# A change to a kernel

A Trainium2 kernel in raw Bass. Each change is traced through the code before it is run; then its result is given, and at the end why.

## The inputs

From the reference program:

~~~python
kernel_name = 'mk_rec_standalone_d1_rec_r8_d56f49'
~~~

The reference program's inputs, by name, type and shape:

~~~text
r_feature_vals: float32 [1024, 39]
r_feature_ids: int32 [1024, 39]
L0_rec_emb: float32 [125000, 16]
L0_rec_bias_emb: float32 [125000, 1]
L0_rec_cin_W0: float32 [200, 1521]
L0_rec_cin_b0: float32 [200]
L0_rec_cin_W1: float32 [200, 3900]
L0_rec_cin_b1: float32 [200]
L0_rec_cin_W2: float32 [200, 3900]
L0_rec_cin_b2: float32 [200]
L0_rec_dnn_W0: float32 [400, 624]
L0_rec_dnn_b0: float32 [400]
L0_rec_dnn_W1: float32 [400, 400]
L0_rec_dnn_b1: float32 [400]
L0_rec_fc_W: float32 [1, 800]
L0_rec_fc_b: float32 [1]
~~~

## The kernel

This version passes the check below.

~~~python
from contextlib import ExitStack
import concourse.bass as bass
from concourse import mybir
P = 128
BATCH = 1024
FIELDS = 39
DIM = 16
VOCAB = 125000
EMB_COLS = DIM + 1
OUTS = 200
HID = 100
DNN = 400
TILES = BATCH // P
CHUNKS = TILES * DIM
SHIFTS = FIELDS // 2 + 1
PAIRS = SHIFTS * FIELDS
X_ROW = FIELDS + SHIFTS - 1
K_LAYER = [PAIRS, HID * FIELDS, HID * FIELDS]
KT = [-(-(k + 1) // P) for k in K_LAYER]
KT0 = [0, KT[0], KT[0] + KT[1]]
KT_ALL = sum(KT)
COL0 = [P * k for k in KT0]
QUARTER = 32
H_QUARTER = 22
H_PLAIN = HID - 4 * H_QUARTER
K_PLAIN = H_PLAIN * FIELDS
KT_PLAIN = -(-(K_PLAIN + 1) // P)
KT_QUARTERED = -(-(H_QUARTER * FIELDS) // QUARTER)
Q_COLS = QUARTER * KT_QUARTERED
GROUP = 4
GROUPS = [-(-k // GROUP) for k in KT]
RING = 3
PIECES = [1, 5, 5]
HSPLIT = [-(-(2 * GROUP * QUARTER * j) // FIELDS) for j in range(4)] + [H_QUARTER]
GROUPS_Q = GROUPS[1] - 1
assert KT_PLAIN == GROUP and KT_PLAIN + KT_QUARTERED == KT[1] == KT[2]
DENSE_K = [FIELDS * DIM, DNN]
ROWS = [[P] * k for k in KT] + [[min(P, k - t) for t in range(0, k, P)] for k in DENSE_K]
GROUPS += [-(-len(ROWS[job]) // GROUP) for job in (3, 4)]
FIRST, SECOND = 3, 4
DKT = len(ROWS[FIRST]) + len(ROWS[SECOND])
STAGE = 1000
STAGES = 8
F32 = mybir.dt.float32
F32R = mybir.dt.float32r
I32 = mybir.dt.int32
ALU = mybir.AluOpType
ACT = mybir.ActivationFunctionType
AX_X = mybir.AxisListType.X
PRO = GROUPS[0]
STEP = sum(GROUPS[0:3])
LAST = CHUNKS - 1
DENSE_STEP = GROUPS[FIRST] + GROUPS[SECOND]
CIN_GROUPS = STEP * CHUNKS
def first_group(i):
    return PRO + GROUPS[1] + GROUPS[0] + STEP * (i - 1)
def dense_group(i):
    return CIN_GROUPS + GROUPS[FIRST] + DENSE_STEP * (i - 1)
def groups_of(job, c):
    return [(job, c, q) for q in range(GROUPS[job])]
def step_groups(i):
    return groups_of(0, i + 1) + groups_of(1, i) + groups_of(2, i - 1)
def dense_groups(i):
    return groups_of(FIRST, i) + groups_of(SECOND, i - 1)
def group_tiles(job, q):
    return range(GROUP * q, min(GROUP * q + GROUP, len(ROWS[job])))
def group_parts(job, q):
    parts = []
    for t in group_tiles(job, q):
        at = (t % GROUP) * P
        if parts and parts[-1][0] == ROWS[job][t]:
            parts[-1] = (parts[-1][0], slice(parts[-1][1].start, at + P))
        else:
            parts.append((ROWS[job][t], slice(at, at + P)))
    return parts
def quartered(job, q):
    return job in (1, 2) and q > 0
def start_groups():
    return groups_of(0, 0) + groups_of(0, 1) + groups_of(1, 0)
def is_first(c):
    return isinstance(c, int) and c == 0
def tail_groups():
    return groups_of(1, LAST) + groups_of(2, LAST - 1) + groups_of(2, LAST) + groups_of(FIRST, 0) + dense_groups(1)
def rec_kernel(nc, x_store, vals, ids, table, w0_ab, w0_ba, w1, w2, d0, d0_b, d1, d1_b, fc_w, fc_b, out):
    with ExitStack() as ctx:
        def sb(name, shape, dt):
            return ctx.enter_context(nc.sbuf_tensor(name, shape, dt))
        def sem(name):
            return ctx.enter_context(nc.semaphore(name))
        W = sb("W", [P, KT_ALL * 2 * OUTS], F32R)
        prods = sb("prods", [P, KT_ALL * P], F32)
        xhi = sb("xhi", [P, RING, GROUP * P], F32R)
        xlo = sb("xlo", [P, RING, GROUP * P], F32R)
        xin = sb("xin", [P, 2 * DIM * X_ROW], F32)
        xq = sb("xq", [P, 2, 4, DIM * FIELDS], F32)
        raw = sb("raw", [P, FIELDS * EMB_COLS], F32)
        val = sb("val", [P, TILES * FIELDS], F32)
        idi = sb("idi", [P, TILES * FIELDS], I32)
        idf = sb("idf", [P, TILES * FIELDS], F32)
        neg = sb("neg", [P, TILES * FIELDS], F32)
        idx = sb("idx", [P, FIELDS], I32)
        fbias = sb("fbias", [P, TILES * FIELDS], F32)
        ident = sb("ident", [P, P], F32)
        fcw = sb("fcw", [P, 2 * OUTS + DNN], F32)
        fcb = sb("fcb", [P, 1], F32)
        acc_lo = sb("acc_lo", [P, 3, OUTS], F32)
        acc_sum = sb("acc_sum", [P, 3, OUTS], F32)
        h = [sb("h1", [P, HID], F32), sb("h2", [P, HID], F32)]
        hq = [sb("h1q", [P, 4, H_QUARTER], F32), sb("h2q", [P, 4, H_QUARTER], F32)]
        spent = sb("spent", [P, 3, OUTS], F32)
        part = sb("part", [P, 3 * CHUNKS], F32)
        dense_part = sb("dense_part", [P, TILES], F32)
        sums = sb("sums", [P, 4 * TILES], F32)
        total = sb("total", [P, 3 * TILES], F32)
        score = sb("score", [P, TILES], F32)
        n0, n1 = len(ROWS[FIRST]) * DNN, len(ROWS[SECOND]) * DNN
        raw_d0 = prods[:, 0:n0].rearrange("p (k o) -> p k o", o=DNN)
        raw_d1 = prods[:, n0:n0 + n1].rearrange("p (k o) -> p k o", o=DNN)
        dense_bias = prods[:, n0 + n1:n0 + n1 + 2 * DNN]
        dense_w = W[:, 0:DKT * 2 * DNN].rearrange("p (k two o) -> p k two o", two=2, o=DNN)
        assert n0 + n1 + 2 * DNN <= COL0[2] and DKT * 2 * DNN <= KT0[2] * 2 * OUTS
        dense_x = raw[:, 0:DENSE_K[0]]
        at = COL0[2]
        dense_sum = [prods[:, at:at + DNN], prods[:, at + DNN:at + 2 * DNN]]
        dense_h = prods[:, at + 2 * DNN:at + 3 * DNN]
        dense_spent = prods[:, at + 3 * DNN:at + 4 * DNN]
        def quartered_products(layer):
            at = COL0[layer] + KT_PLAIN * P
            return prods[:, at:at + 4 * Q_COLS].rearrange("p (q c) -> p q c", q=4)
        turn = [ctx.enter_context(nc.psum_tensor(f"turn{r}", [P, GROUP * P], F32)) for r in range(RING)]
        acc = [ctx.enter_context(nc.psum_tensor(f"acc{n}", [P, 512], F32)) for n in range(3)]
        s_small = sem("small_loaded")
        s_fc = sem("fc_loaded")
        s_stage = [sem(f"staged{n}") for n in range(STAGES)]
        s_wsum = sem("w0_summed")
        s_whi = sem("weights_high")
        s_wlo = sem("weights_low")
        s_pad = sem("pads_set")
        s_ident = sem("ident_set")
        s_ids = sem("ids_step")
        s_mark = sem("pool_waited")
        s_idx = sem("idx_copied")
        s_gather = sem("rows_gathered")
        s_xin = sem("inputs_scaled")
        s_xstore = sem("inputs_stored")
        s_xq = sem("inputs_quartered")
        s_prod = [sem(f"products{n}") for n in range(3)]
        s_turn = [sem(f"turned{n}") for n in range(5)]
        s_turnq = [None, sem("turned_quartered1"), sem("turned_quartered2")]
        s_xhi = sem("x_high")
        s_xlo = sem("x_low")
        s_mm = sem("group_multiplied")
        s_acclo = [sem(f"acc_low_copied{n}") for n in range(3)]
        s_acc = [sem(f"acc_summed{n}") for n in range(5)]
        s_h = [sem("h1_ready"), sem("h2_ready")]
        s_hq = [sem("h1_quartered"), sem("h2_quartered")]
        s_dot = [sem(f"fc_dotted{n}") for n in range(3)]
        s_draw = sem("dense_raw_loaded")
        s_dwhi = sem("dense_weights_high")
        s_dwlo = sem("dense_weights_low")
        s_dx = sem("dense_x_copied")
        s_dh = sem("dense_hidden")
        s_ddot = sem("dense_dotted")
        s_fin = sem("final_step")
        s_out = sem("output_stored")
        block = ctx.enter_context(nc.Block())
        per = STAGE // OUTS
        pieces = []
        for layer, src in ((0, w0_ab), (1, w1), (2, w2)):
            for t in range(0, KT[layer], per):
                n = min(per, KT[layer] - t)
                pieces.append((src, t, KT0[layer] + t, n, "first" if layer == 0 else "whole"))
                if layer == 0:
                    pieces.append((w0_ba, t, KT0[layer] + t, n, "second"))
        splits = [i for i, p in enumerate(pieces) if p[4] != "first"]
        def staged(i):
            return prods[:, STAGE * (i % STAGES):STAGE * (i % STAGES) + pieces[i][3] * OUTS]
        def splits_before_reuse(i):
            old = i - STAGES + (pieces[i - STAGES][4] == "first")
            return sum(1 for k in splits if k <= old)
        def split_source(i):
            return staged(i - 1 if pieces[i][4] == "second" else i).rearrange("p (k o) -> p k o", o=OUTS)
        def weight_half(i, half):
            _, _, k0, n, _ = pieces[i]
            return W[:, k0 * 2 * OUTS:(k0 + n) * 2 * OUTS].rearrange(
                "p (k two o) -> p k two o", two=2, o=OUTS)[:, :, half, :]
        @block.sync
        def _(sp):
            sp.dma_start(idi[:], ids.rearrange("(p t) m -> p (t m)", p=P)).then_inc(s_small, 16)
            sp.dma_start(val[:], vals.rearrange("(p t) m -> p (t m)", p=P)).then_inc(s_small, 16)
            for i, (src, t, k0, n, kind) in enumerate(pieces):
                if i >= STAGES:
                    sp.wait_ge(s_wlo, splits_before_reuse(i))
                sp.dma_start(staged(i).rearrange("p (k o) -> p k o", k=n),
                             src[:, t:t + n, :]).then_inc(s_stage[i % STAGES], 16)
            sp.dma_start(fcw[:], fc_w.partition_broadcast(P)).then_inc(s_fc, 16)
            sp.dma_start(fcb[:], fc_b.partition_broadcast(P)).then_inc(s_fc, 16)
            def quarter_inputs(tile, reuse):
                sp.wait_ge(s_xin, 3 * tile + 3)
                if reuse:
                    sp.wait_ge(s_prod[2], (tile - 1) * (PIECES[2] * DIM))
                sp.dma_start(x_store[bass.ds(tile * P, P), :].rearrange("p (d m) -> p d m", m=FIELDS),
                             xin[:, bass.ds((tile % 2) * (DIM * X_ROW), DIM * X_ROW)].rearrange(
                                 "p (d x) -> p d x", x=X_ROW)[:, :, 0:FIELDS]).then_inc(s_xstore, 16)
                sp.wait_ge(s_xstore, 16 * tile + 16)
                for i in range(4):
                    sp.dma_start(xq[QUARTER * i:QUARTER * (i + 1), bass.ds(tile % 2, 1), :, :].squeeze(1),
                                 x_store[bass.ds(tile * P, P), :].rearrange(
                                     "(q s) x -> s q x", q=4)).then_inc(s_xq, 16)
            quarter_inputs(0, False)
            quarter_inputs(1, False)
            with sp.Fori(2, TILES) as tile:
                quarter_inputs(tile, True)
            sp.wait_ge(s_turn[0], GROUPS[0] * CHUNKS)
            sp.wait_ge(s_turn[1], CHUNKS)
            sp.wait_ge(s_turnq[1], GROUPS_Q * CHUNKS)
            sp.dma_start(raw_d0, d0).then_inc(s_draw, 16)
            sp.dma_start(raw_d1, d1).then_inc(s_draw, 16)
            sp.dma_start(dense_bias[:, 0:DNN], d0_b.partition_broadcast(P)).then_inc(s_draw, 16)
            sp.dma_start(dense_bias[:, DNN:2 * DNN], d1_b.partition_broadcast(P)).then_inc(s_draw, 16)
            def load_dense(tile):
                sp.dma_start(dense_x, x_store[bass.ds(tile * P, P), :]).then_inc(s_dx, 16)
            load_dense(0)
            with sp.Fori(1, TILES) as tile:
                sp.wait_ge(s_turn[FIRST], GROUPS[FIRST] * tile)
                load_dense(tile)
            sp.wait_ge(s_fin, 6)
            sp.dma_start(out.rearrange("(p t) -> p t", p=P), score[:]).then_inc(s_out, 16)
            sp.wait_ge(s_out, 16)
        @block.gpsimd
        def _(pool):
            def waited():
                pool.sem_inc(s_mark, 1)
            def copy_idx(tile):
                nc.gpsimd.tensor_copy(idx[:], idi[:, bass.ds(tile * FIELDS, FIELDS)]).then_inc(s_idx, 1)
                pool.wait_ge(s_idx, tile + 1)
                waited()
            def gather(m):
                nc.gpsimd.indirect_dma_start(
                    out=raw[:, m * EMB_COLS:(m + 1) * EMB_COLS], out_offset=None, in_=table,
                    in_offset=bass.IndirectOffsetOnAxis(ap=idx[:, m:m + 1], axis=0)).then_inc(s_gather, 16)
            def scale(tile):
                pool.wait_ge(s_gather, tile * (16 * FIELDS) + 16 * FIELDS)
                waited()
                rows = raw[:].rearrange("p (m d) -> p d m", d=EMB_COLS)
                v = val[:, bass.ds(tile * FIELDS, FIELDS)]
                x = xin[:, bass.ds((tile % 2) * (DIM * X_ROW), DIM * X_ROW)].rearrange("p (d x) -> p d x", x=X_ROW)
                more = X_ROW - FIELDS
                nc.gpsimd.tensor_tensor(x[:, :, 0:FIELDS], rows[:, 0:DIM, :],
                                        v.unsqueeze(1).broadcast_to([P, DIM, FIELDS]), ALU.mult).then_inc(s_xin, 1)
                nc.gpsimd.tensor_tensor(x[:, :, FIELDS:X_ROW], rows[:, 0:DIM, 0:more],
                                        v[:, 0:more].unsqueeze(1).broadcast_to([P, DIM, more]),
                                        ALU.mult).then_inc(s_xin, 1)
                nc.gpsimd.tensor_tensor(fbias[:, bass.ds(tile * FIELDS, FIELDS)], rows[:, DIM, :], v,
                                        ALU.mult).then_inc(s_xin, 1)
                pool.wait_ge(s_xin, 3 * tile + 3)
                waited()
            def product0(c, tile, d, reuse):
                if reuse:
                    pool.wait_ge(s_turn[0], GROUPS[0] * c)
                    waited()
                x = xin[:, bass.ds((tile % 2) * (DIM * X_ROW) + d * X_ROW, X_ROW)]
                wrapped = bass.AP(tensor=x.tensor, offset=x.offset, ap=[list(x.ap[0]), [1, SHIFTS], [1, FIELDS]])
                nc.gpsimd.tensor_tensor(
                    prods[:, 0:PAIRS].rearrange("p (s a) -> p s a", a=FIELDS),
                    x[:, 0:FIELDS].unsqueeze(1).broadcast_to([P, SHIFTS, FIELDS]), wrapped,
                    ALU.mult).then_inc(s_prod[0], 1)
            def product(layer, c, tile, d, reuse):
                pool.wait_ge(s_h[layer - 1], c + 1)
                if reuse:
                    pool.wait_ge(s_turn[layer], c)
                waited()
                x = xin[:, bass.ds((tile % 2) * (DIM * X_ROW) + d * X_ROW, FIELDS)]
                nc.gpsimd.tensor_tensor(
                    prods[:, COL0[layer]:COL0[layer] + K_PLAIN].rearrange("p (h m) -> p h m", m=FIELDS),
                    h[layer - 1][:, HID - H_PLAIN:HID].unsqueeze(2).broadcast_to([P, H_PLAIN, FIELDS]),
                    x.unsqueeze(1).broadcast_to([P, H_PLAIN, FIELDS]), ALU.mult).then_inc(s_prod[layer], 1)
                pool.wait_ge(s_hq[layer - 1], 4 * c + 4)
                waited()
                out = quartered_products(layer)
                x = xq[:].rearrange("p t q x -> p (t q) x")
                x = x[:, bass.ds((tile % 2) * 4, 4), bass.ds(d * FIELDS, FIELDS)]
                for j in range(4):
                    a, b = HSPLIT[j], HSPLIT[j + 1]
                    if reuse:
                        last = min(2 * j + 3, GROUPS_Q)
                        pool.wait_ge(s_turnq[layer], GROUPS_Q * (c - 1) + last)
                        waited()
                    nc.gpsimd.tensor_tensor(
                        out[:, :, a * FIELDS:b * FIELDS].rearrange("p q (h m) -> p q h m", m=FIELDS),
                        hq[layer - 1][:, :, a:b].unsqueeze(3).broadcast_to([P, 4, b - a, FIELDS]),
                        x.unsqueeze(2).broadcast_to([P, 4, b - a, FIELDS]), ALU.mult).then_inc(s_prod[layer], 1)
            def step(k, m):
                def chunk(m):
                    return k * DIM + m, k + m // DIM, m % DIM
                product0(*chunk(m + 1), True)
                product(1, *chunk(m), True)
                product(2, *chunk(m - 1), True)
            nc.gpsimd.memset(ident[:], 0.0).then_inc(s_ident, 1)
            pool.wait_ge(s_ident, 1)
            nc.gpsimd.affine_select(out=ident[:], in_=ident[:], compare_op=ALU.not_equal, fill=1.0, base=0,
                                    pattern=[[-1, P]], channel_multiplier=1).then_inc(s_ident, 1)
            pool.wait_ge(s_ids, 4)
            copy_idx(0)
            for m in range(FIELDS):
                gather(m)
            pool.wait_ge(s_small, 32)
            scale(0)
            pool.wait_ge(s_pad, 1)
            product0(0, 0, 0, False)
            product0(1, 0, 1, True)
            pool.wait_ge(s_xq, 64)
            product(1, 0, 0, 0, False)
            product0(2, 0, 2, True)
            product(1, 1, 0, 1, True)
            product(2, 0, 0, 0, False)
            with pool.Fori(0, TILES - 1) as k:
                copy_idx(k + 1)
                for j in range(DIM):
                    for m in range(4 * j, min(4 * j + 4, FIELDS)):
                        gather(m)
                    if j == 11:
                        pool.wait_ge(s_xq, 64 * k + 64)
                        scale(k + 1)
                    if j == 14:
                        pool.wait_ge(s_xq, 64 * k + 128)
                    step(k, j + 2)
            with pool.Fori(2, DIM - 1) as d:
                t = TILES - 1
                product0(d + (t * DIM + 1), t, d + 1, True)
                product(1, d + t * DIM, t, d, True)
                product(2, d + (t * DIM - 1), t, d - 1, True)
            product(1, LAST, TILES - 1, DIM - 1, True)
            product(2, LAST - 1, TILES - 1, DIM - 2, True)
            product(2, LAST, TILES - 1, DIM - 1, True)
        @block.tensor
        def _(pe):
            def turn_group(n, slot, job, c, q):
                if not (isinstance(n, int) and n < RING):
                    pe.wait_ge(s_xlo, n - (RING - 1))
                if job == 0:
                    pe.wait_ge(s_prod[0], c + 1)
                elif job < 3:
                    pe.wait_ge(s_prod[job], PIECES[job] * c + 1)
                elif job == FIRST:
                    pe.wait_ge(s_dx, 16 * c + 16)
                else:
                    pe.wait_ge(s_dh, c + 1)
                src = prods[:, COL0[job]:COL0[job] + P * KT[job]] if job < 3 else dense_x if job == FIRST else dense_h
                for t in group_tiles(job, q):
                    rows, at = ROWS[job][t], (t % GROUP) * P
                    mm = pe.transpose(turn[slot][0:rows, at:at + P], src[:, t * P:t * P + rows], ident[:])
                mm.then_inc(s_turn[job], 1)
            def multiply_group(n, slot, job, c, q):
                pe.wait_ge(s_xlo, n + 1)
                bank = acc[job] if job < 3 else acc[job - 3]
                if q == 0 and not is_first(c):
                    pe.wait_ge(s_acc[job], c)
                elif q == 0 and job >= 3:
                    pe.wait_ge(s_acc[job - 3], CHUNKS)
                    pe.wait_ge(s_dwlo, 2)
                for t in group_tiles(job, q):
                    rows, at = ROWS[job][t], (t % GROUP) * P
                    hi, lo = xhi[0:rows, slot, at:at + P], xlo[0:rows, slot, at:at + P]
                    end = t == len(ROWS[job]) - 1
                    if job < 3:
                        w = W[:, (KT0[job] + t) * 2 * OUTS:(KT0[job] + t + 1) * 2 * OUTS]
                        pe.matmul(bank[:, 0:2 * OUTS], hi, w, start=(t == 0), stop=end, skip_group_check=True)
                        mm = pe.matmul(bank[:, 0:OUTS], lo, w[:, 0:OUTS], start=False, stop=end,
                                       skip_group_check=True)
                    else:
                        k = t if job == FIRST else len(ROWS[FIRST]) + t
                        whi, wlo = dense_w[0:rows, k, 0, :], dense_w[0:rows, k, 1, :]
                        pe.matmul(bank[:, 0:DNN], hi, whi, start=(t == 0), stop=False)
                        pe.matmul(bank[:, 0:DNN], hi, wlo, start=False, stop=False)
                        mm = pe.matmul(bank[:, 0:DNN], lo, whi, start=False, stop=end)
                mm.then_inc(s_mm, 1)
            def run(n0, slot0, groups, ahead, fresh=False):
                if fresh:
                    for g in range(min(2, len(groups))):
                        turn_group(n0 + g, (slot0 + g) % RING, *groups[g])
                following = groups + ahead
                for g in range(len(groups)):
                    if g + 2 < len(following) and not quartered(following[g + 2][0], following[g + 2][2]):
                        turn_group(n0 + (g + 2), (slot0 + g + 2) % RING, *following[g + 2])
                    multiply_group(n0 + g, (slot0 + g) % RING, *groups[g])
            pe.wait_ge(s_ident, 2)
            pe.wait_ge(s_pad, 1)
            run(0, 0, start_groups(), step_groups(1)[:2], fresh=True)
            run(first_group(1), 0, step_groups(1), step_groups(2)[:2])
            with pe.Fori(2, LAST - 1) as i:
                run(first_group(i), 0, step_groups(i), step_groups(i + 1)[:2])
            run(first_group(LAST - 1), 0, step_groups(LAST - 1), tail_groups()[:2])
            run(first_group(LAST), 0, tail_groups(), dense_groups(2)[:2])
            with pe.Fori(2, TILES - 1) as i:
                run(dense_group(i), 2, dense_groups(i), dense_groups(i + 1)[:2])
            run(dense_group(TILES - 1), 2, dense_groups(TILES - 1), [])
            run(dense_group(TILES), 2, groups_of(SECOND, TILES - 1), [], fresh=True)
        @block.scalar
        def _(act):
            for s, i in enumerate(splits):
                if pieces[i][4] == "second":
                    act.wait_ge(s_wsum, s + 1)
                else:
                    act.wait_ge(s_stage[i % STAGES], 16 * (i // STAGES + 1))
                nc.scalar.activation(weight_half(i, 0), split_source(i), ACT.Copy).then_inc(s_whi, 1)
            def high(n, slot, job, c, q):
                if quartered(job, q):
                    act.wait_ge(s_turnq[job], GROUPS_Q * c + q)
                elif job in (1, 2):
                    act.wait_ge(s_turn[job], c + 1)
                else:
                    act.wait_ge(s_turn[job], GROUPS[job] * c + (q + 1))
                if not (isinstance(n, int) and n < RING):
                    act.wait_ge(s_mm, n - (RING - 1))
                for rows, cols in group_parts(job, q):
                    op = nc.scalar.activation(xhi[0:rows, slot, cols], turn[slot][0:rows, cols], ACT.Copy)
                op.then_inc(s_xhi, 1)
            def low_copy(layer, c, n_last):
                act.wait_ge(s_mm, n_last + 1)
                if not is_first(c):
                    act.wait_ge(s_acc[layer], c)
                nc.scalar.activation(acc_lo[:, layer, :], acc[layer][:, OUTS:2 * OUTS],
                                     ACT.Copy).then_inc(s_acclo[layer], 1)
            def relu(layer, c):
                act.wait_ge(s_acc[layer], c + 1)
                if not is_first(c):
                    act.wait_ge(s_prod[layer + 1], PIECES[layer + 1] * (c - 1) + 1)
                nc.scalar.activation(h[layer][:], acc_sum[:, layer, 0:HID], ACT.Relu).then_inc(s_h[layer], 1)
            def quarter(layer, c, i):
                act.wait_ge(s_acc[layer], c + 1)
                if not is_first(c):
                    act.wait_ge(s_prod[layer + 1], PIECES[layer + 1] * c)
                for q in range(4):
                    op = nc.scalar.activation(
                        hq[layer][QUARTER * i:QUARTER * (i + 1), q, :],
                        acc_sum[QUARTER * q:QUARTER * (q + 1), layer, H_QUARTER * i:H_QUARTER * (i + 1)], ACT.Relu)
                op.then_inc(s_hq[layer], 1)
            def dense_relu(tile):
                act.wait_ge(s_acc[FIRST], tile + 1)
                if not is_first(tile):
                    act.wait_ge(s_turn[SECOND], tile)
                nc.scalar.activation(dense_h, dense_sum[0], ACT.Relu).then_inc(s_dh, 1)
            def dense_split(n, src, k0):
                act.wait_ge(s_draw, 64)
                act.wait_ge(s_mm, first_group(LAST) + GROUPS[1])
                nc.scalar.activation(dense_w[:, k0:k0 + n, 0, :], src, ACT.Copy).then_inc(s_dwhi, 1)
            def run(n0, slot0, groups, then):
                for g in range(len(groups)):
                    high(n0 + g, (slot0 + g) % RING, *groups[g])
                    for what in then.get(g, ()):
                        what()
            run(0, 0, start_groups(), {
                1: [lambda: low_copy(0, 0, 1), lambda: relu(0, 0)] + [lambda i=i: quarter(0, 0, i) for i in range(4)],
                5: [lambda: low_copy(0, 1, 3), lambda: relu(0, 1)],
                11: [lambda i=i: quarter(0, 1, i) for i in range(4)]})
            def step(i, n, second=False):
                then = {g: [] for g in range(STEP)}
                if second:
                    then[1] += [lambda: low_copy(1, i - 1, n - 1)]
                    then[2] += [lambda: relu(1, i - 1)]
                else:
                    then[1] += [lambda: low_copy(2, i - 2, n - 1)]
                for k in range(4):
                    then[k + 2 * second] += [lambda k=k: quarter(1, i - 1, k)]
                    then[k + 9] += [lambda k=k: quarter(0, i + 1, k)]
                then[3] += [lambda: low_copy(0, i + 1, n + 1)]
                then[5] += [lambda: relu(0, i + 1)]
                then[11] += [lambda: low_copy(1, i, n + 9)]
                then[13] += [lambda: relu(1, i)]
                run(n, 0, step_groups(i), then)
            step(1, first_group(1), second=True)
            with act.Fori(2, LAST - 1) as i:
                step(i, first_group(i))
            step(LAST - 1, first_group(LAST - 1))
            n = first_group(LAST)
            run(n, 0, tail_groups(), {
                0: [lambda: quarter(1, LAST - 1, 0)],
                1: [lambda: low_copy(2, LAST - 2, n - 1), lambda: quarter(1, LAST - 1, 1)],
                2: [lambda: quarter(1, LAST - 1, 2)],
                3: [lambda: quarter(1, LAST - 1, 3)],
                9: [lambda: low_copy(1, LAST, n + 7)],
                10: [lambda: relu(1, LAST)],
                11: [lambda: quarter(1, LAST, 0), lambda: quarter(1, LAST, 1)],
                12: [lambda: quarter(1, LAST, 2), lambda: quarter(1, LAST, 3)],
                17: [lambda: low_copy(2, LAST - 1, n + 15)],
                18: [lambda: dense_split(len(ROWS[FIRST]), raw_d0, 0)],
                20: [lambda: dense_split(len(ROWS[SECOND]), raw_d1, len(ROWS[FIRST]))],
                25: [lambda: low_copy(2, LAST, n + 23)],
                26: [lambda: dense_relu(0)]})
            with act.Fori(2, TILES - 1) as i:
                run(dense_group(i), 2, dense_groups(i), {0: [lambda: dense_relu(i - 1)]})
            run(dense_group(TILES - 1), 2, dense_groups(TILES - 1), {0: [lambda: dense_relu(TILES - 2)]})
            dense_relu(TILES - 1)
            run(dense_group(TILES), 2, groups_of(SECOND, TILES - 1), {})
        @block.vector
        def _(dve):
            dve.wait_ge(s_small, 32)
            nc.vector.tensor_copy(idf[:], idi[:]).then_inc(s_ids, 1)
            dve.wait_ge(s_ids, 1)
            nc.vector.tensor_scalar(neg[:], idf[:], 0.0, float(VOCAB), ALU.is_lt, ALU.mult).then_inc(s_ids, 1)
            dve.wait_ge(s_ids, 2)
            nc.vector.tensor_tensor(idf[:], idf[:], neg[:], ALU.add).then_inc(s_ids, 1)
            dve.wait_ge(s_ids, 3)
            nc.vector.tensor_scalar(idi[:], idf[:], 0.0, float(VOCAB - 1), ALU.max, ALU.min).then_inc(s_ids, 1)
            for s, i in enumerate(splits):
                if pieces[i][4] == "second":
                    for k in (i - 1, i):
                        dve.wait_ge(s_stage[k % STAGES], 16 * (k // STAGES + 1))
                    nc.vector.tensor_tensor(staged(i - 1), staged(i - 1), staged(i), ALU.add).then_inc(s_wsum, 1)
                dve.wait_ge(s_whi, s + 1)
                nc.vector.tensor_tensor(weight_half(i, 1), split_source(i), weight_half(i, 0).bitcast(F32),
                                        ALU.subtract).then_inc(s_wlo, 1)
            dve.wait_ge(s_wlo, len(splits))
            for layer in range(3):
                one = COL0[layer] + (K_PLAIN if layer else PAIRS)
                end = COL0[layer] + (KT_PLAIN if layer else KT[0]) * P
                nc.vector.memset(prods[:, one:one + 1], 1.0)
                nc.vector.memset(prods[:, one + 1:end], 0.0)
                if layer:
                    last = nc.vector.memset(quartered_products(layer)[:, :, H_QUARTER * FIELDS:Q_COLS], 0.0)
            last.then_inc(s_pad, 1)
            dve.wait_ge(s_fc, 32)
            def turn_group(n, slot, layer, c, q):
                dve.wait_ge(s_prod[layer], PIECES[layer] * c + ((q + 1) // 2 + 1))
                dve.wait_ge(s_xlo, n - (RING - 1))
                tiles = len(group_tiles(layer, q))
                first = group_tiles(layer, q)[0] - KT_PLAIN
                src = quartered_products(layer)[:, :, first * QUARTER:(first + tiles) * QUARTER]
                nc.vector.transpose(
                    turn[slot][:, 0:tiles * P].rearrange("p (t q s) -> p t q s", q=4, s=QUARTER),
                    src.rearrange("p q (t k) -> p t q k", k=QUARTER)).then_inc(s_turnq[layer], 1)
            def low(n, slot, job, c, q):
                dve.wait_ge(s_xhi, n + 1)
                for rows, cols in group_parts(job, q):
                    op = nc.vector.tensor_tensor(xlo[0:rows, slot, cols], turn[slot][0:rows, cols],
                                                 xhi[0:rows, slot, cols].bitcast(F32), ALU.subtract)
                op.then_inc(s_xlo, 1)
            def add(layer, c):
                dve.wait_ge(s_acclo[layer], c + 1)
                if not is_first(c):
                    dve.wait_ge(s_dot[layer], c)
                    if layer < 2:
                        dve.wait_ge(s_h[layer], c)
                        dve.wait_ge(s_hq[layer], 4 * c)
                nc.vector.tensor_tensor(acc_sum[:, layer, :], acc[layer][:, 0:OUTS], acc_lo[:, layer, :],
                                        ALU.add).then_inc(s_acc[layer], 1)
            def dot(layer, c):
                o, f, n = ((HID, 0, HID), (HID, HID, HID), (0, 2 * HID, OUTS))[layer]
                dve.wait_ge(s_acc[layer], c + 1)
                nc.vector.scalar_tensor_tensor(
                    out=spent[:, layer, 0:n], in0=acc_sum[:, layer, o:o + n], scalar=0.0, in1=fcw[:, f:f + n],
                    op0=ALU.max, op1=ALU.mult,
                    accum_out=part[:, bass.ds(c + layer * CHUNKS, 1)]).then_inc(s_dot[layer], 1)
            def dense_add(layer, tile):
                last = dense_group(tile) + 1 if layer == 0 else dense_group(tile + 1) + 2
                if layer == 0 and is_first(tile):
                    last = CIN_GROUPS + 1
                dve.wait_ge(s_mm, last + 1)
                if not is_first(tile):
                    if layer == 0:
                        dve.wait_ge(s_dh, tile)
                    else:
                        dve.wait_ge(s_ddot, tile)
                nc.vector.tensor_tensor(dense_sum[layer], acc[layer][:, 0:DNN],
                                        dense_bias[:, layer * DNN:(layer + 1) * DNN],
                                        ALU.add).then_inc(s_acc[FIRST + layer], 1)
            def dense_dot(tile):
                dve.wait_ge(s_acc[SECOND], tile + 1)
                nc.vector.scalar_tensor_tensor(
                    out=dense_spent, in0=dense_sum[1], scalar=0.0, in1=fcw[:, 2 * OUTS:2 * OUTS + DNN],
                    op0=ALU.max, op1=ALU.mult,
                    accum_out=dense_part[:, bass.ds(tile, 1)]).then_inc(s_ddot, 1)
            def dense_split(s, n, src, k0):
                dve.wait_ge(s_dwhi, s + 1)
                nc.vector.tensor_tensor(dense_w[:, k0:k0 + n, 1, :], src, dense_w[:, k0:k0 + n, 0, :].bitcast(F32),
                                        ALU.subtract).then_inc(s_dwlo, 1)
            def run(n0, slot0, groups, then, ahead=()):
                following = groups + list(ahead)
                for g in range(len(groups)):
                    if g + 2 < len(following) and quartered(following[g + 2][0], following[g + 2][2]):
                        turn_group(n0 + (g + 2), (slot0 + g + 2) % RING, *following[g + 2])
                    low(n0 + g, (slot0 + g) % RING, *groups[g])
                    for what in then.get(g, ()):
                        what()
            run(0, 0, start_groups(), {
                1: [lambda: add(0, 0), lambda: dot(0, 0)],
                5: [lambda: add(0, 1), lambda: dot(0, 1)]})
            def step(i, n, second=False, ahead=()):
                run(n, 0, step_groups(i), {
                    1: [(lambda: add(1, i - 1)) if second else (lambda: add(2, i - 2))],
                    2: [(lambda: dot(1, i - 1)) if second else (lambda: dot(2, i - 2))],
                    3: [lambda: add(0, i + 1)],
                    4: [lambda: dot(0, i + 1)],
                    11: [lambda: add(1, i)],
                    12: [lambda: dot(1, i)]}, ahead)
            step(1, first_group(1), second=True)
            with dve.Fori(2, LAST - 1) as i:
                step(i, first_group(i))
            step(LAST - 1, first_group(LAST - 1), ahead=tail_groups()[:2])
            run(first_group(LAST), 0, tail_groups(), {
                1: [lambda: add(2, LAST - 2)],
                2: [lambda: dot(2, LAST - 2)],
                9: [lambda: add(1, LAST)],
                10: [lambda: dot(1, LAST)],
                17: [lambda: add(2, LAST - 1)],
                18: [lambda: dot(2, LAST - 1), lambda: dense_split(0, len(ROWS[FIRST]), raw_d0, 0)],
                20: [lambda: dense_split(1, len(ROWS[SECOND]), raw_d1, len(ROWS[FIRST]))],
                25: [lambda: add(2, LAST)],
                26: [lambda: dot(2, LAST), lambda: dense_add(0, 0)]})
            def dense_step(i):
                run(dense_group(i), 2, dense_groups(i), {
                    0: [lambda: dense_add(0, i - 1)],
                    1: [lambda: dense_add(1, i - 2), lambda: dense_dot(i - 2)]})
            with dve.Fori(2, TILES - 1) as i:
                dense_step(i)
            dense_step(TILES - 1)
            dense_add(0, TILES - 1)
            dense_add(1, TILES - 2)
            dense_dot(TILES - 2)
            run(dense_group(TILES), 2, groups_of(SECOND, TILES - 1), {})
            n = dense_group(TILES)
            dve.wait_ge(s_mm, n + 1)
            dve.wait_ge(s_ddot, TILES - 1)
            nc.vector.tensor_tensor(dense_sum[1], acc[1][:, 0:DNN], dense_bias[:, DNN:2 * DNN],
                                    ALU.add).then_inc(s_acc[SECOND], 1)
            dense_dot(TILES - 1)
            for layer in range(3):
                dve.wait_ge(s_dot[layer], CHUNKS)
            dve.wait_ge(s_xin, 3 * TILES)
            nc.vector.tensor_reduce(sums[:, 0:3 * TILES], part[:].rearrange("p (n d) -> p n d", d=DIM),
                                    AX_X, ALU.add).then_inc(s_fin, 1)
            nc.vector.tensor_reduce(sums[:, 3 * TILES:4 * TILES], fbias[:].rearrange("p (t m) -> p t m", m=FIELDS),
                                    AX_X, ALU.add).then_inc(s_fin, 1)
            dve.wait_ge(s_fin, 2)
            T = TILES
            nc.vector.tensor_tensor(total[:, 0:T], sums[:, 0:T], sums[:, T:2 * T], ALU.add).then_inc(s_fin, 1)
            nc.vector.tensor_tensor(total[:, T:2 * T], sums[:, 2 * T:3 * T], sums[:, 3 * T:4 * T],
                                    ALU.add).then_inc(s_fin, 1)
            dve.wait_ge(s_fin, 4)
            nc.vector.tensor_tensor(total[:, 2 * T:3 * T], total[:, 0:T], total[:, T:2 * T], ALU.add).then_inc(s_fin, 1)
            dve.wait_ge(s_fin, 5)
            dve.wait_ge(s_ddot, TILES)
            nc.vector.scalar_tensor_tensor(out=score[:], in0=total[:, 2 * T:3 * T], scalar=fcb[:, 0:1],
                                           in1=dense_part[:], op0=ALU.add, op1=ALU.add).then_inc(s_fin, 1)
def kernel(**inputs):
    import numpy as np
    import concourse.bacc as bacc
    from concourse.bass_utils import run_bass_kernel_spmd
    a = {k: np.asarray(v) for k, v in inputs.items()}
    def rows_to_tiles(rows, tiles):
        full = np.zeros((tiles * P, rows.shape[1]), np.float32)
        full[:rows.shape[0]] = rows
        return np.ascontiguousarray(full.reshape(tiles, P, -1).transpose(1, 0, 2))
    w0 = a["L0_rec_cin_W0"]
    field = np.arange(FIELDS)
    left = np.tile(field, SHIFTS)
    right = (left + np.repeat(np.arange(SHIFTS), FIELDS)) % FIELDS
    ab = np.concatenate([w0[:, left * FIELDS + right].T, a["L0_rec_cin_b0"][None]])
    ba = np.zeros((PAIRS, OUTS), np.float32)
    ba[FIELDS:] = w0[:, right[FIELDS:] * FIELDS + left[FIELDS:]].T
    def quartered_rows(n):
        rows, n_q = a[f"L0_rec_cin_W{n}"].T, H_QUARTER * FIELDS
        plain = rows_to_tiles(np.concatenate([rows[4 * n_q:], a[f"L0_rec_cin_b{n}"][None]]), KT_PLAIN)
        full = np.zeros((4, Q_COLS, OUTS), np.float32)
        full[:, :n_q] = rows[:4 * n_q].reshape(4, n_q, OUTS)
        full = full.reshape(4, KT_QUARTERED, QUARTER, OUTS).transpose(0, 2, 1, 3).reshape(P, KT_QUARTERED, OUTS)
        return np.concatenate([plain, full], axis=1)
    d0 = a["L0_rec_dnn_W0"].reshape(DNN, FIELDS, DIM).transpose(2, 1, 0).reshape(DIM * FIELDS, DNN)
    arrays = {
        "vals": a["r_feature_vals"],
        "ids": a["r_feature_ids"],
        "table": np.concatenate([a["L0_rec_emb"], a["L0_rec_bias_emb"]], axis=1),
        "w0_ab": rows_to_tiles(ab, KT[0]),
        "w0_ba": rows_to_tiles(ba, KT[0]),
        "w1": quartered_rows(1),
        "w2": quartered_rows(2),
        "d0": rows_to_tiles(d0, len(ROWS[FIRST])),
        "d0_b": a["L0_rec_dnn_b0"],
        "d1": rows_to_tiles(a["L0_rec_dnn_W1"].T, len(ROWS[SECOND])),
        "d1_b": a["L0_rec_dnn_b1"],
        "fc_w": a["L0_rec_fc_W"].reshape(-1),
        "fc_b": a["L0_rec_fc_b"],
    }
    nc = bacc.Bacc("TRN2", target_bir_lowering=False, num_devices=1)
    args = [nc.dram_tensor(n, v.shape, mybir.dt.from_np(v.dtype), kind="ExternalInput").ap()
            for n, v in arrays.items()]
    args.append(nc.dram_tensor("scores", (BATCH,), F32, kind="ExternalOutput").ap())
    x_store = nc.dram_tensor("x_store", (BATCH, DIM * FIELDS), F32, kind="Internal").ap()
    rec_kernel(nc, x_store, *args)
    r = run_bass_kernel_spmd(nc, [{n: np.ascontiguousarray(v) for n, v in arrays.items()}], core_ids=[0])
    return r.results[0]["scores"]
~~~

## The check

Each version is built for the chip and then run in the instruction-level simulator with its race detector on. The run must end, and the outputs must be finite and agree with the reference within bounds. A version can fail by a data race, a semaphore race, a deadlock, NaN or inf, wrong values, a read of memory that it has not written, or a refusal by the build. The simulator fills memory that was never written with NaN and refuses most reads of bytes that still belong to an earlier tile.

## Change 1, to the kernel above

~~~diff
--- before.py
+++ after.py
@@ -56,10 +56,22 @@
     return PRO + GROUPS[1] + GROUPS[0] + STEP * (i - 1)
 def dense_group(i):
     return CIN_GROUPS + GROUPS[FIRST] + DENSE_STEP * (i - 1)
+ORDER = [list(range(n)) for n in GROUPS]
+ORDER[1] = [1, 2, 3, 4, 5, 6, 7, 0]
+ORDER[2] = [1, 2, 3, 4, 0, 5, 6, 7]
+PLAIN_PIECE = [None, 4, 2]
+def pieces_before(layer, q):
+    if q == 0:
+        return PLAIN_PIECE[layer] + 1
+    j = (q - 1) // 2
+    return j + 1 + (j >= PLAIN_PIECE[layer])
 def groups_of(job, c):
-    return [(job, c, q) for q in range(GROUPS[job])]
+    return [(job, c, q) for q in ORDER[job]]
+L0_DONE = 5
+L1_DONE = 9
 def step_groups(i):
-    return groups_of(0, i + 1) + groups_of(1, i) + groups_of(2, i - 1)
+    l0, l1 = groups_of(0, i + 1), groups_of(1, i)
+    return l0[:1] + l1[:4] + l0[1:] + l1[4:] + groups_of(2, i - 1)
 def dense_groups(i):
     return groups_of(FIRST, i) + groups_of(SECOND, i - 1)
 def group_tiles(job, q):
@@ -266,21 +278,24 @@
                     x[:, 0:FIELDS].unsqueeze(1).broadcast_to([P, SHIFTS, FIELDS]), wrapped,
                     ALU.mult).then_inc(s_prod[0], 1)
             def product(layer, c, tile, d, reuse):
-                pool.wait_ge(s_h[layer - 1], c + 1)
-                if reuse:
-                    pool.wait_ge(s_turn[layer], c)
-                waited()
-                x = xin[:, bass.ds((tile % 2) * (DIM * X_ROW) + d * X_ROW, FIELDS)]
-                nc.gpsimd.tensor_tensor(
-                    prods[:, COL0[layer]:COL0[layer] + K_PLAIN].rearrange("p (h m) -> p h m", m=FIELDS),
-                    h[layer - 1][:, HID - H_PLAIN:HID].unsqueeze(2).broadcast_to([P, H_PLAIN, FIELDS]),
-                    x.unsqueeze(1).broadcast_to([P, H_PLAIN, FIELDS]), ALU.mult).then_inc(s_prod[layer], 1)
                 pool.wait_ge(s_hq[layer - 1], 4 * c + 4)
                 waited()
                 out = quartered_products(layer)
-                x = xq[:].rearrange("p t q x -> p (t q) x")
-                x = x[:, bass.ds((tile % 2) * 4, 4), bass.ds(d * FIELDS, FIELDS)]
-                for j in range(4):
+                xs = xq[:].rearrange("p t q x -> p (t q) x")
+                xs = xs[:, bass.ds((tile % 2) * 4, 4), bass.ds(d * FIELDS, FIELDS)]
+                x = xin[:, bass.ds((tile % 2) * (DIM * X_ROW) + d * X_ROW, FIELDS)]
+                for piece in range(PIECES[layer]):
+                    if piece == PLAIN_PIECE[layer]:
+                        pool.wait_ge(s_h[layer - 1], c + 1)
+                        if reuse:
+                            pool.wait_ge(s_turn[layer], c)
+                        waited()
+                        nc.gpsimd.tensor_tensor(
+                            prods[:, COL0[layer]:COL0[layer] + K_PLAIN].rearrange("p (h m) -> p h m", m=FIELDS),
+                            h[layer - 1][:, HID - H_PLAIN:HID].unsqueeze(2).broadcast_to([P, H_PLAIN, FIELDS]),
+                            x.unsqueeze(1).broadcast_to([P, H_PLAIN, FIELDS]), ALU.mult).then_inc(s_prod[layer], 1)
+                        continue
+                    j = piece - (piece > PLAIN_PIECE[layer])
                     a, b = HSPLIT[j], HSPLIT[j + 1]
                     if reuse:
                         last = min(2 * j + 3, GROUPS_Q)
@@ -289,7 +304,7 @@
                     nc.gpsimd.tensor_tensor(
                         out[:, :, a * FIELDS:b * FIELDS].rearrange("p q (h m) -> p q h m", m=FIELDS),
                         hq[layer - 1][:, :, a:b].unsqueeze(3).broadcast_to([P, 4, b - a, FIELDS]),
-                        x.unsqueeze(2).broadcast_to([P, 4, b - a, FIELDS]), ALU.mult).then_inc(s_prod[layer], 1)
+                        xs.unsqueeze(2).broadcast_to([P, 4, b - a, FIELDS]), ALU.mult).then_inc(s_prod[layer], 1)
             def step(k, m):
                 def chunk(m):
                     return k * DIM + m, k + m // DIM, m % DIM
@@ -341,7 +356,7 @@
                 if job == 0:
                     pe.wait_ge(s_prod[0], c + 1)
                 elif job < 3:
-                    pe.wait_ge(s_prod[job], PIECES[job] * c + 1)
+                    pe.wait_ge(s_prod[job], PIECES[job] * c + pieces_before(job, q))
                 elif job == FIRST:
                     pe.wait_ge(s_dx, 16 * c + 16)
                 else:
@@ -354,24 +369,26 @@
             def multiply_group(n, slot, job, c, q):
                 pe.wait_ge(s_xlo, n + 1)
                 bank = acc[job] if job < 3 else acc[job - 3]
-                if q == 0 and not is_first(c):
+                first, last = q == ORDER[job][0], q == ORDER[job][-1]
+                if first and not is_first(c):
                     pe.wait_ge(s_acc[job], c)
-                elif q == 0 and job >= 3:
+                elif first and job >= 3:
                     pe.wait_ge(s_acc[job - 3], CHUNKS)
                     pe.wait_ge(s_dwlo, 2)
-                for t in group_tiles(job, q):
+                tiles = group_tiles(job, q)
+                for t in tiles:
                     rows, at = ROWS[job][t], (t % GROUP) * P
                     hi, lo = xhi[0:rows, slot, at:at + P], xlo[0:rows, slot, at:at + P]
-                    end = t == len(ROWS[job]) - 1
+                    start, end = first and t == tiles[0], last and t == tiles[-1]
                     if job < 3:
                         w = W[:, (KT0[job] + t) * 2 * OUTS:(KT0[job] + t + 1) * 2 * OUTS]
-                        pe.matmul(bank[:, 0:2 * OUTS], hi, w, start=(t == 0), stop=end, skip_group_check=True)
+                        pe.matmul(bank[:, 0:2 * OUTS], hi, w, start=start, stop=end, skip_group_check=True)
                         mm = pe.matmul(bank[:, 0:OUTS], lo, w[:, 0:OUTS], start=False, stop=end,
                                        skip_group_check=True)
                     else:
                         k = t if job == FIRST else len(ROWS[FIRST]) + t
                         whi, wlo = dense_w[0:rows, k, 0, :], dense_w[0:rows, k, 1, :]
-                        pe.matmul(bank[:, 0:DNN], hi, whi, start=(t == 0), stop=False)
+                        pe.matmul(bank[:, 0:DNN], hi, whi, start=start, stop=False)
                         pe.matmul(bank[:, 0:DNN], hi, wlo, start=False, stop=False)
                         mm = pe.matmul(bank[:, 0:DNN], lo, whi, start=False, stop=end)
                 mm.then_inc(s_mm, 1)
@@ -425,7 +442,7 @@
             def relu(layer, c):
                 act.wait_ge(s_acc[layer], c + 1)
                 if not is_first(c):
-                    act.wait_ge(s_prod[layer + 1], PIECES[layer + 1] * (c - 1) + 1)
+                    act.wait_ge(s_prod[layer + 1], PIECES[layer + 1] * (c - 1) + (PLAIN_PIECE[layer + 1] + 1))
                 nc.scalar.activation(h[layer][:], acc_sum[:, layer, 0:HID], ACT.Relu).then_inc(s_h[layer], 1)
             def quarter(layer, c, i):
                 act.wait_ge(s_acc[layer], c + 1)
@@ -458,16 +475,17 @@
                 then = {g: [] for g in range(STEP)}
                 if second:
                     then[1] += [lambda: low_copy(1, i - 1, n - 1)]
-                    then[2] += [lambda: relu(1, i - 1)]
+                    then[2] += [lambda k=k: quarter(1, i - 1, k) for k in range(4)]
+                    then[3] += [lambda: relu(1, i - 1)]
                 else:
                     then[1] += [lambda: low_copy(2, i - 2, n - 1)]
+                then[L0_DONE + 2] += [lambda: low_copy(0, i + 1, n + L0_DONE)]
                 for k in range(4):
-                    then[k + 2 * second] += [lambda k=k: quarter(1, i - 1, k)]
-                    then[k + 9] += [lambda k=k: quarter(0, i + 1, k)]
-                then[3] += [lambda: low_copy(0, i + 1, n + 1)]
-                then[5] += [lambda: relu(0, i + 1)]
-                then[11] += [lambda: low_copy(1, i, n + 9)]
-                then[13] += [lambda: relu(1, i)]
+                    then[L0_DONE + 3 + k // 2] += [lambda k=k: quarter(0, i + 1, k)]
+                    then[L1_DONE + 5 + k // 2] += [lambda k=k: quarter(1, i, k)]
+                then[L0_DONE + 5] += [lambda: relu(0, i + 1)]
+                then[L1_DONE + 2] += [lambda: low_copy(1, i, n + L1_DONE)]
+                then[L1_DONE + 7] += [lambda: relu(1, i)]
                 run(n, 0, step_groups(i), then)
             step(1, first_group(1), second=True)
             with act.Fori(2, LAST - 1) as i:
@@ -475,10 +493,7 @@
             step(LAST - 1, first_group(LAST - 1))
             n = first_group(LAST)
             run(n, 0, tail_groups(), {
-                0: [lambda: quarter(1, LAST - 1, 0)],
-                1: [lambda: low_copy(2, LAST - 2, n - 1), lambda: quarter(1, LAST - 1, 1)],
-                2: [lambda: quarter(1, LAST - 1, 2)],
-                3: [lambda: quarter(1, LAST - 1, 3)],
+                1: [lambda: low_copy(2, LAST - 2, n - 1)],
                 9: [lambda: low_copy(1, LAST, n + 7)],
                 10: [lambda: relu(1, LAST)],
                 11: [lambda: quarter(1, LAST, 0), lambda: quarter(1, LAST, 1)],
@@ -522,7 +537,7 @@
             last.then_inc(s_pad, 1)
             dve.wait_ge(s_fc, 32)
             def turn_group(n, slot, layer, c, q):
-                dve.wait_ge(s_prod[layer], PIECES[layer] * c + ((q + 1) // 2 + 1))
+                dve.wait_ge(s_prod[layer], PIECES[layer] * c + pieces_before(layer, q))
                 dve.wait_ge(s_xlo, n - (RING - 1))
                 tiles = len(group_tiles(layer, q))
                 first = group_tiles(layer, q)[0] - KT_PLAIN
@@ -585,19 +600,20 @@
                         what()
             run(0, 0, start_groups(), {
                 1: [lambda: add(0, 0), lambda: dot(0, 0)],
-                5: [lambda: add(0, 1), lambda: dot(0, 1)]})
-            def step(i, n, second=False, ahead=()):
+                5: [lambda: add(0, 1), lambda: dot(0, 1)]}, step_groups(1)[:2])
+            def step(i, n, second=False, last=False):
+                ahead = tail_groups()[:2] if last else step_groups(i + 1)[:2]
                 run(n, 0, step_groups(i), {
                     1: [(lambda: add(1, i - 1)) if second else (lambda: add(2, i - 2))],
                     2: [(lambda: dot(1, i - 1)) if second else (lambda: dot(2, i - 2))],
-                    3: [lambda: add(0, i + 1)],
-                    4: [lambda: dot(0, i + 1)],
-                    11: [lambda: add(1, i)],
-                    12: [lambda: dot(1, i)]}, ahead)
+                    L0_DONE + 2: [lambda: add(0, i + 1)],
+                    L0_DONE + 3: [lambda: dot(0, i + 1)],
+                    L1_DONE + 2: [lambda: add(1, i)],
+                    L1_DONE + 3: [lambda: dot(1, i)]}, ahead)
             step(1, first_group(1), second=True)
             with dve.Fori(2, LAST - 1) as i:
                 step(i, first_group(i))
-            step(LAST - 1, first_group(LAST - 1), ahead=tail_groups()[:2])
+            step(LAST - 1, first_group(LAST - 1), last=True)
             run(first_group(LAST), 0, tail_groups(), {
                 1: [lambda: add(2, LAST - 2)],
                 2: [lambda: dot(2, LAST - 2)],
~~~

### Trace

1. Hunks in order.
- ORDER, PLAIN_PIECE, pieces_before, groups_of, step_groups: new order of groups; touches every group number n and slot n % 3.
- Pool `product`: quartered pieces first; the plain piece is fifth (layer 1) or third (layer 2); touches prods, h, hq, s_prod, s_turn, s_turnq.
- PE `turn_group`: new s_prod threshold.
- PE `multiply_group`: start/stop and the s_acc wait follow ORDER; banks acc[0..2].
- ACT `relu`: new s_prod threshold.
- ACT `step` and tail: low_copy, quarter and relu are moved.
- DVE `turn_group`: new threshold.
- DVE run/step: `ahead` is now passed in the start run and in every step; add and dot are moved.

2. Constants. PAIRS=780, KT=[7,31,31], GROUPS=[2,8,8,2,1], GROUPS_Q=7, STEP=18, first_group(1)=12, HSPLIT=[0,7,14,20,22]. ORDER is built after `GROUPS +=`, so it has five entries. A step is: pos 0 l0 q0; 1-4 l1 q1-4; 5 l0 q1; 6-9 l1 q5,6,7,0; 10-17 l2 q1,2,3,4,0,5,6,7. L0_DONE=5 and L1_DONE=9 are the last positions of layers 0 and 1. 18 % 3 = 0, so every step starts at slot 0.

3. Do the thresholds cover the bytes read? Layer 1: q=1..7 gives 1,1,2,2,3,3,4 and q=0 gives 5. Pool pieces 0..3 are j=0..3 and piece 4 is plain. Group q=2 reads columns to 256; piece 0 writes to 7*39=273. q=4 reads to 512 against 546; q=6 to 768 against 780; q=7 to 864 against 858 plus the pads. Layer 2: q=1..4 gives 1,1,2,2; q=0 gives 3; q=5,6 gives 4; q=7 gives 5. In Pool `j = piece - (piece > PLAIN_PIECE[layer])` makes pieces 3,4 into j=2,3. All match.

4. Can Pool overwrite products still to be turned? Piece j waits for s_turnq at 7(c-1)+min(2j+3,7). Piece 0 reaches column 272, inside q=3, and waits for 3. Quartered groups keep ascending order in both ORDER lists, so the count still names the right groups, and ACT's `GROUPS_Q * c + q` holds too. The plain piece keeps `pool.wait_ge(s_turn[layer], c)`; it now stands only where the plain columns are written. Closed.

5. h and hq. `relu` at c waits for 5(c-1)+5 or 5(c-1)+3, exactly when the plain piece of c-1 has read h. `quarter` waits for 5c, all pieces. Pool waits for s_hq before the first piece and s_h before the plain one. Closed.

6. Accumulation. The first matmul of layer 1 is q=1, t=4: `start = first and t == tiles[0]`, over 400 columns. The last is q=0, t=3. The Trainium skill's PSUM page says a first_mm clears the bits of the whole 2 KiB bank. Does interleaving l0 inside l1 clear another sum? acc[0] and acc[1] are separate [P,512] fp32 tensors, one bank each, so the l1 start does not touch l0's open sum. For dense jobs ORDER is a plain range, so flags are unchanged. The first group in a bank waits for s_acc >= c, so no PE write meets the readers.

7. Start run. Positions 4-10 are (1,0,1..7), and 11 is (1,0,0). DVE iteration 2 turns (1,0,1), needing s_prod[1] >= 1, which needs four quarters; ACT runs them at iteration 1 after DVE's add(0,0). relu(0,1) at ACT 5 now waits for s_prod[1] >= 5. Is that a cycle? product(1,0) has reuse False, needs only s_hq and s_h from ACT 1, and follows product0(1). No cycle.

8. DVE iteration 11 now turns position 13, (1,1,1), before low 11, and needs s_prod[1] >= 6. That needs quarter(0,1), which ACT issues after high 11. High 11 needs PE's turn of (1,0,0) at PE iteration 9 (s_prod[1] >= 5, s_xlo >= 9) and s_mm >= 9. Neither needs low 11. product0(2) needs s_turn[0] >= 4, already there. Closed.

9. Step 1, n=12. PE multiply at position 1 waits for s_acc[1] >= 1. add(1,0) is at DVE iteration 1, after turning position 3 (s_prod[1] >= 7) and low 1. ACT's high 1 needs s_mm >= 11; low_copy(1,0,11) needs s_mm >= 12, group 11, the true last l1 group. quarter(1,0) at 2 and relu(1,0) at 3 feed product(2,0), first needed by DVE iteration 8. Progress is possible.

10. Middle step i. low_copy(0,i+1,n+5) at 7 needs s_mm >= n+6; PE iteration 5 has no turn of its own. DVE add at 7 precedes quarters at 8,9 and relu at 10. The quarters need s_prod[1] >= 5(i+1), product(1,i), whose h inputs came in step i-1 and whose turn waits name chunk i-1. low_copy(1,i,n+9) at 11 needs s_mm >= n+10; PE iteration 9 turns nothing (11 is quartered). Quarters of layer 1 at 14,15 need s_prod[2] >= 5i, product(2,i-1), fed by step i-1. PE iteration 7 turns l1 q0, iteration 12 l2 q0, iteration 16 the next l0 q0: each product precedes in Pool order; the first two depend on earlier steps, and product0(i+2) waits for the turn of (0,i+1,1), at PE iteration 3 of this step. DVE iteration 17 turns next l1 q1, fed by quarter(0,i+1) at ACT 9 of this step. No back edge.

11. Ahead hand-over. PE skips quartered groups; DVE must take exactly those. Start and steps pass `step_groups(i+1)[:2]`: l0 q0 by PE, l1 q1 by DVE at n+19, slot 1. Step LAST-1 passes tail_groups()[:2], now q1 and q2 of LAST, both quartered: DVE iterations 16 and 17. PE passes the same list and skips both. No group is lost or turned twice.

12. Tail. The removed quarter(1,LAST-1) calls are replaced by those at 14,15 in step LAST-1, with relu at 16, so each runs once. l1 LAST ends at position 7: low_copy(1,LAST,n+7) is right. relu(1,LAST) at 10 needs s_prod[2] >= 5(LAST-1)+3; its inputs are all available. Quarters at 11,12 precede DVE's need at iteration 14. l2 LAST-1 ends at n+15 and l2 LAST at n+23, as used. dense_split's s_mm >= n+8 still follows all readers of W for layers 0 and 1.

13. Reused products. raw_d0 lands after s_turn[0]=256, s_turn[1]=128 and s_turnq[1]=896, all l1 turns. dense_sum[0] overlays l2's plain columns: dense_add(0,0) waits for s_mm >= 2306, past PE's turn at iteration 18 (the skill's TensorE page keeps matmuls in program order). dense_sum[1] and dense_h overlay quartered columns read by DVE before that add; ACT is ordered through s_acc.

14. Python: `last` and `x`/`xs` are locally bound, the lambdas bind k, and the largest `then` index is 16, below 18. No new operand shape appears.

15. Weighing: no fault was found. The riskiest new access is DVE's early turn of (1,1,1) in the start run, closed by quarter(0,1) at ACT 11 depending on nothing after low 10. The forecast is that the version passes.

Verdict before the run: it passes the check (chance of passing: 90 in 100).

### Result

The version passed the check.

## Why change 1 passed

A near version deadlocked:

~~~text
DeadlockException: Deadlock detected!
simulate(): machine quiescent with 42 timeline(s) still parked — deadlock:
  core 0 I-2062: parked on SemWait { wait: SyncWait { sync_type: semaphore, id: 133, ant_name: Some("x_low"), wait_mode: sem_ge_imm, wait_value: Some(21), wait_reg: None }, receive_overhead_ns: 29 }
  core 0 I-2081: parked on DeviceAcq
~~~

From that version to this one:

~~~diff
--- before.py
+++ after.py
@@ -601,6 +601,7 @@
             run(0, 0, start_groups(), {
                 1: [lambda: add(0, 0), lambda: dot(0, 0)],
-                5: [lambda: add(0, 1), lambda: dot(0, 1)]})
-            def step(i, n, second=False, ahead=()):
+                5: [lambda: add(0, 1), lambda: dot(0, 1)]}, step_groups(1)[:2])
+            def step(i, n, second=False, last=False):
+                ahead = tail_groups()[:2] if last else step_groups(i + 1)[:2]
                 run(n, 0, step_groups(i), {
                     1: [(lambda: add(1, i - 1)) if second else (lambda: add(2, i - 2))],
@@ -613,5 +614,5 @@
             with dve.Fori(2, LAST - 1) as i:
                 step(i, first_group(i))
-            step(LAST - 1, first_group(LAST - 1), ahead=tail_groups()[:2])
+            step(LAST - 1, first_group(LAST - 1), last=True)
             run(first_group(LAST), 0, tail_groups(), {
                 1: [lambda: add(2, LAST - 2)],
~~~

The fragile place is the hand-over between runs on DVE. In the new step order, position 1 is `(1, i, 1)`, a quartered group. PE skips it, and DVE's loop turns only position `g + 2`, so the previous run must turn it through `ahead`. The start run now passes `step_groups(1)[:2]`, and `step` passes `step_groups(i + 1)[:2]` or the tail's first two groups.

The near version's start run has no `ahead`, and its `step` defaults to `ahead=()`. In step 1 group 13, `(1, 1, 1)`, is therefore never turned. ACT waits on the count `GROUPS_Q * c + q`, which the next group's turn can meet, so the shortfall stays hidden at first. DVE adds only six turns (q=2 to 7), bringing `s_turnq[1]` to 7 + 6 = 13. ACT's `high` for q=7, group 20, waits for 14. DVE's `low` then waits for `s_xhi` 21, and PE's `pe.wait_ge(s_xlo, n + 1)` waits for 21. That equals the printed `x_low` wait value 21; the instruction is likely this PE wait, since the message names no engine.

The deciding rule comes from the code: each quartered group must be turned exactly once on DVE. In the passing kernel before the change, steps began with two layer 0 groups turned by PE, so only the tail needed `ahead` on DVE.

The trace in hindsight. The forecast was right. Step 11 decided it: it shows that PE skips position 1 of each step and that DVE receives exactly that group from the preceding run, with both tail groups taken at iterations 16 and 17. Step 8 shows that the early turn of (1,1,1) has its inputs in time, and step 10 does so for middle steps. Step 13 leaves out that `dense_sum[1]` also overlays the last 112 of layer 2's 512 plain columns; its first write follows `dense_add(0, 0)` on DVE, so the same `s_mm` wait covers it. The result settles the progress doubts of steps 7 to 10 for the simulator; a chip was not run. No step rested on left-out lines.

To carry over. When groups are reordered in a software pipeline whose turns are split between two engines, check at every run boundary that each look-ahead group is turned exactly once by the engine that owns it, since a cumulative count can hide a missing turn for several groups.
